# A change to a kernel

A Trainium2 kernel in raw Bass. Each change is traced through the code before it is run; then its result is given, and at the end why.

## The inputs

From the reference program:

~~~python
kernel_name = 'mk_adj_ffn_d1_adj_r2_360ab9'
_drawn_inputs = setup_inputs
def setup_inputs(seed: int=0):
    np.random.seed(seed)
    _w = jnp.asarray
    def _rec_inputs():
        import jax
        import jax.numpy as jnp
        _gk = jax.random.key(seed)
        x = -0.0002928 + 1 * jax.random.normal(jax.random.fold_in(_gk, 1), (128, 128, 128), jnp.float32)
        _a = jax.random.bernoulli(jax.random.fold_in(_gk, 2), 0.125, (128, 128, 128))
        _a = jnp.logical_or(_a, jnp.swapaxes(_a, -1, -2))
        _a = jnp.logical_or(_a, jnp.eye(128, dtype=bool))
        _af = _a.astype(jnp.float32)
        _af = _af * jax.random.uniform(jax.random.fold_in(_gk, 3), (128, 128, 128), jnp.float32, 0.05, 1)
        adj = _af
        return (x, adj)
    x, adj = _rec_inputs()
    def _L0_gnn_setup():
        import jax, jax.numpy as jnp
        import numpy as np
        B, N, F_IN, F_OUT = (8, 1024, 128, 128)
        key = jax.random.key(seed)
        k1, k2, k3, k4 = jax.random.split(key, 4)
        node_features = jax.random.normal(k1, (B, N, F_IN), dtype=jnp.float32)
        adj_matrix = jax.random.uniform(k2, (B, N, N), dtype=jnp.float32)
        lim = 1.0 / np.sqrt(F_IN)
        W = jax.random.uniform(k3, (F_OUT, F_IN), minval=-lim, maxval=lim, dtype=jnp.float32)
        b = jax.random.uniform(k4, (F_OUT,), minval=-lim, maxval=lim, dtype=jnp.float32)
        return {'node_features': node_features, 'adj_matrix': adj_matrix, 'W': W, 'b': b}
    _L0_gnn_all = _L0_gnn_setup()
    _L0_gnn_in = {k: v for k, v in _L0_gnn_all.items() if k in ('W', 'b')}
    del _L0_gnn_all
    def _L0_ffn_setup():
        import jax, jax.numpy as jnp
        import numpy as np
        C = 128
        HID = 512
        E = 8
        TEMP = 1.0
        key = jax.random.key(seed)
        ks = jax.random.split(key, 7)
        x = jax.random.normal(ks[0], (8, 8192, C), dtype=jnp.float32)
        W1 = jax.random.normal(ks[1], (C, HID), dtype=jnp.float32) * 0.02
        b1 = jnp.zeros((HID,), dtype=jnp.float32)
        Wg = jax.random.normal(ks[2], (HID, E), dtype=jnp.float32) * 0.02
        bg = jnp.zeros((E,), dtype=jnp.float32)
        Wd = jax.random.normal(ks[3], (E, HID, C), dtype=jnp.float32) * 0.02
        bd = jnp.zeros((E, C), dtype=jnp.float32)
        return {'x': x, 'W1': W1, 'b1': b1, 'Wg': Wg, 'bg': bg, 'Wd': Wd, 'bd': bd}
    _L0_ffn_all = _L0_ffn_setup()
    _L0_ffn_in = {k: v for k, v in _L0_ffn_all.items() if k in ('W1', 'b1', 'Wg', 'bg', 'Wd', 'bd')}
    del _L0_ffn_all
    return {'x': x, 'adj': adj, 'L0_gnn_W': _L0_gnn_in['W'], 'L0_gnn_b': _L0_gnn_in['b'], 'L0_ffn_W1': _L0_ffn_in['W1'], 'L0_ffn_b1': _L0_ffn_in['b1'], 'L0_ffn_Wg': _L0_ffn_in['Wg'], 'L0_ffn_bg': _L0_ffn_in['bg'], 'L0_ffn_Wd': _L0_ffn_in['Wd'], 'L0_ffn_bd': _L0_ffn_in['bd']}
def setup_inputs(seed=0):
    import zlib
    import numpy as np
    out = dict(_drawn_inputs(seed))
    spreads = {'L0_ffn_b1': (0.0, 0.8), 'L0_ffn_bg': (0.0, 0.432), 'L0_ffn_bd': (0.0, 0.587)}
    factors = {'L0_ffn_W1': 5.062, 'L0_ffn_Wg': 4.886, 'L0_ffn_Wd': 6.693}
    for name, (base, spread) in spreads.items():
        noise = np.random.default_rng([zlib.crc32(name.encode()), seed]).standard_normal(out[name].shape)
        drawn = base * np.exp(spread * noise) if base else spread * noise
        out[name] = jnp.asarray(drawn.astype(out[name].dtype))
    for name, factor in factors.items():
        out[name] = (out[name] * factor).astype(out[name].dtype)
    return out
~~~

## The kernel

This version passes the check below. Parts that the changes do not touch are left out, as marked.

~~~python
from contextlib import ExitStack
import concourse.bass as bass
from concourse import mybir
ALU = mybir.AluOpType
ACT = mybir.ActivationFunctionType
AX_X = mybir.AxisListType.X
F32 = mybir.dt.float32
F32R = mybir.dt.float32r
BF16 = mybir.dt.bfloat16
I32 = mybir.dt.int32
P = 128
GRAPHS = 128
TOKENS = GRAPHS * P
D = 128
HID = 512
HC = HID // P
E = 8
T = 4
GROUPS = GRAPHS // T
GT = T * P
EPS = 1e-5
ROW = D + 3 + E
C_MEAN, C_RSTD, C_TOK, C_BELOW = D, D + 1, D + 2, D + 3
REGION = TOKENS + P
TILES = TOKENS // P + E
QUADS = TILES // T
DVE_TILES = 3
UA, UB = 6, 6
class Step:
    def __init__(self, unroll, k, c):
        self.n = unroll * k + c
        self.slot, self.slot2, self.slot3 = c % unroll, c % 2, c % 3
        self.nth = k + c // unroll
        self.fixed = isinstance(k, int)
def moe_gnn_kernel(nc, x, adj, gnn_w, gnn_b, w1, b1, wg, bg, wd, bd, out):
    with ExitStack() as ctx:
        def sb(name, shape, dt=F32):
            return ctx.enter_context(nc.sbuf_tensor(name, shape, dt))
        def bank(name, shape=(P, 512), dt=F32):
            return ctx.enter_context(nc.psum_tensor(name, list(shape), dt))
        def sem(name):
            return ctx.enter_context(nc.semaphore(name))
        table = nc.dram_tensor("table", [E * REGION + P, ROW], F32).ap()
        ident = sb("ident", [P, P])
        earlier = sb("earlier", [P, P], BF16)
        ones = sb("ones", [P, P], BF16)
        first_wins = sb("first_wins", [P, T, E])
        seed_tok = sb("seed_tok", [P, T], I32)
        group_tokens = sb("group_tokens", [P, T])
        minus_half = sb("minus_half", [P, 2 * T])
        pace = sb("pace", [1, 1])
        pace_out = sb("pace_out", [1, UB])
        gnn_w_sb = sb("gnn_w_sb", [P, D])
        gnn_wt = sb("gnn_wt", [P, D])
        gnn_b_row = sb("gnn_b_row", [1, D])
        gnn_b_rest = sb("gnn_b_rest", [1, 2, D])
        gnn_b_part = sb("gnn_b_part", [1, 3, T, D], BF16)
        gnn_b3 = sb("gnn_b3", [3, GT], BF16)
        w1_sb = sb("w1_sb", [P, HID])
        w1_hi = sb("w1_hi", [P, HID], F32R)
        w1_lo = sb("w1_lo", [P, HID], F32R)
        b1_col = sb("b1_col", [P, HC])
        wg_sb = sb("wg_sb", [P, HC, 32])
# ... lines 64 to 72 stand in the diff
        bn = sb("bn", [P, 2 * T, 6])
        m_sum = sb("m_sum", [P, 2 * T])
        m_diff = sb("m_diff", [P, 2 * T])
        m_sq = sb("m_sq", [P, 2 * T])
        m_between = sb("m_between", [P, 2 * T])
        m_within = sb("m_within", [P, 2 * T])
        mean1 = sb("mean1", [P, T])
        shift1 = sb("shift1", [P, T])
        deg = sb("deg", [P, 2, T])
        pow_in = sb("pow_in", [P, 3 * T])
        pow_out = sb("pow_out", [P, 2 * T])
        dinv = sb("dinv", [P, 2, T])
        xhat = sb("xhat", [P, T, D])
        xhat_t = sb("xhat_t", [P, GT])
        adj_t = sb("adj_t", [P, T, P])
        feats = sb("feats", [P, T, D])
        agg = sb("agg", [P, T, D])
        rows = sb("rows", [P, UA, T, ROW])
        x2hat = sb("x2hat", [P, T, D])
        x2hat_hi = sb("x2hat_hi", [P, 2, GT], F32R)
        x2hat_lo = sb("x2hat_lo", [P, 2, GT], F32R)
        hidden = sb("hidden", [P, 2, HC, GT])
        logits_t = sb("logits_t", [P, GT])
        logit = sb("logit", [P, T, E])
        top = sb("top", [P, T])
        cand = sb("cand", [P, T, E])
        best = sb("best", [P, T])
        chosen = sb("chosen", [P, T, E], BF16)
        base = sb("base", [P, E])
        place = sb("place", [P, T, E])
        place_own = sb("place_own", [P, T, E])
# ... lines 104 to 126 stand in the diff
        tanh_half = sb("tanh_half", [P, T, E])
        soft = sb("soft", [P, T, E])
        soft_r = sb("soft_r", [P, T, E])
        soft_sum = sb("soft_sum", [P, T])
        denom = sb("denom", [P, T])
        prob = sb("prob", [P, 2, T])
        yhat = sb("yhat", [P, T, D])
        yhat_hi = sb("yhat_hi", [P, 2, GT], F32R)
        yhat_lo = sb("yhat_lo", [P, 2, GT], F32R)
        result = sb("result", [P, UB, T, D])
        token = sb("token", [P, UB, T], I32)
        ps_x = bank("ps_x")
        ps_a = bank("ps_a")
        ps_f = bank("ps_f")
        ps_u = bank("ps_u")
        ps_h = [bank("ps_h0"), bank("ps_h1")]
        ps_g = bank("ps_g")
        ps_r = bank("ps_r")
        partial_ps = ps_r[:].rearrange("p (t c e) -> p t e c", t=T, c=HC)[:, :, 0:E]
        rank_ps = ps_r[:, 64:64 + (T + 1) * E].rearrange("p (t e) -> p t e", t=T + 1)
        ps_y = [ps_a, ps_f, ps_u, ps_g]
        gnn_in = sem("gnn_in")
        gnn_b_step = sem("gnn_b_step")
        gnn_b_in = sem("gnn_b_in")
        ffn_in = sem("ffn_in")
        experts_in = sem("experts_in")
        const_pool = sem("const_pool")
# ... lines 154 to 159 stand in the diff
        a_load = [sem(f"a_load{s}") for s in range(UA)]
        at_ps = sem("at_ps")
        at_sb = sem("at_sb")
        moment_step = sem("moment_step")
        stat = sem("stat")
        pow1 = sem("pow1")
        pow2 = sem("pow2")
        deg_ok = sem("deg_ok")
        dinv_ok = sem("dinv_ok")
        xhat_ok = sem("xhat_ok")
        xhat_act = sem("xhat_act")
        shift1_ok = sem("shift1_ok")
        xt_ps = sem("xt_ps")
        xt_sb = sem("xt_sb")
        f_ps = sem("f_ps")
        f_sb = sem("f_sb")
        u_ps = sem("u_ps")
        agg_ok = sem("agg_ok")
        x1_ok = sem("x1_ok")
        x2hat_ok = sem("x2hat_ok")
        x2t_ps = sem("x2t_ps")
# ... lines 181 to 192 left out
        numbered = sem("numbered")
        scattered = [sem(f"scattered{s}") for s in range(UA)]
        tab_step = sem("tab_step")
        tab_ok = sem("tab_ok")
        fill_ok = sem("fill_ok")
        fill_in = sem("fill_in")
        b_load = [sem(f"b_load{s}") for s in range(UB)]
# ... lines 200 to 210 left out
        res_ok = sem("res_ok")
        stored = [sem(f"stored{s}") for s in range(UB)]
        block = ctx.enter_context(nc.Block())
        def after(eng, s, n):
            if not (isinstance(n, int) and n <= 0):
                eng.wait_ge(s, n)
# ... lines 217 to 219 left out
        A_FIRST, A_LOOP, A_END = -1, 5, GROUPS - 3
        B_LOOP, B_END = 5, QUADS - 5
        assert (A_END - A_LOOP) % UA == 0 and (B_END - B_LOOP) % UB == 0
        def phase_a(eng, body):
            for c in range(A_FIRST, A_LOOP):
                body(0, c)
            with eng.Fori(0, (A_END - A_LOOP) // UA) as k:
                for j in range(UA):
                    body(k, A_LOOP + j)
            for c in range(A_END, GROUPS + 4):
                body(0, c)
        def phase_b(eng, body):
            for c in range(-1, B_LOOP):
                body(0, c)
            with eng.Fori(0, (B_END - B_LOOP) // UB) as k:
                for j in range(UB):
                    body(k, B_LOOP + j)
            for c in range(B_END, QUADS + 1):
                body(0, c)
        def group(k, c):
            if isinstance(k, int) and not 0 <= c < GROUPS:
                return None
            return Step(UA, k, c)
        def quad(k, c):
            if isinstance(k, int) and not 0 <= c < QUADS:
                return None
            return Step(UB, k, c)
        def fill(eng, experts):
            eng.wait_ge(fill_ok, 1)
# ... lines 249 to 254 stand in the diff
                after(sp, x1_ok, g.n - UA + 1)
                sp.dma_start(x_in[:, g.slot], x_view[bass.ds(g.n, 1)].rearrange("a p t f -> (a p) t f")
                             ).then_inc(x_load[g.slot], 16)
                after(sp, at_ps, g.n - UA + 1)
                sp.dma_start(adj_in[:, g.slot], adj_view[bass.ds(g.n, 1)].rearrange("a p t f -> (a p) t f")
# ... lines 260 to 289 stand in the diff
            pool.memset(bg_col[:], 0.0).then_inc(const_pool, 1)
            pool.memset(minus_half[:], -0.5)
            pool.memset(bn[:], 0.0)
            pool.memset(pow_in[:], 1.0)
            pool.memset(group_tokens[:], float(GT))
            pool.memset(pace[:], 0.0)
            pool.memset(ident[:], 0.0)
            pool.memset(earlier[:], 1.0)
            pool.memset(ones[:], 1.0)
            pool.memset(wg_sb[:], 0.0)
# ... lines 300 to 306 stand in the diff
            pool.wait_ge(const_pool, 2)
            pool.affine_select(out=ident[:], in_=ident[:], compare_op=ALU.not_equal, fill=1.0, base=0,
                               pattern=[[-1, P]], channel_multiplier=1)
            pool.affine_select(out=earlier[:], in_=earlier[:], compare_op=ALU.is_gt, fill=0.0, base=0,
# ... lines 311 to 318 stand in the diff
                after(pool, xhat_ok, g.n)
                pool.tensor_tensor(pow_out[:], pow_in[:, T:3 * T], minus_half[:], ALU.pow).then_inc(pow1, 1)
            def powers2(g):
                pool.wait_ge(stat, g.n + 3)
                pool.tensor_tensor(rows[:, g.slot, :, C_RSTD], pow_in[:, 0:T], minus_half[:, 0:T], ALU.pow
                                   ).then_inc(pow2, 1)
            def scatter(g):
                pool.wait_ge(row_ok, g.n + 1)
                after(pool, numbered, g.n)
                if not (g.fixed and g.n == GROUPS - 1):
                    pool.tensor_tensor(rows[:, (g.slot + 1) % UA, :, C_TOK], rows[:, g.slot, :, C_TOK],
                                       group_tokens[:], ALU.add).then_inc(numbered, 1)
                for t in range(T):
                    pool.indirect_dma_start(table, bass.IndirectOffsetOnAxis(ap=index[:, g.slot, t:t + 1], axis=0),
                                            rows[:, g.slot, t], None).then_inc(scattered[g.slot], 16)
            def body(k, c):
                if g := group(k, c + 1):
                    powers1(g)
                if g := group(k, c - 1):
# ... lines 338 to 343 stand in the diff
                pool.wait_ge(res_ok, T * (q.n + 1))
                after(pool, paced, q.n)
                pool.tensor_tensor(pace_out[:, q.slot:q.slot + 1], pace[:], pace[:], ALU.add).then_inc(paced, 1)
                for t in range(T):
                    pool.indirect_dma_start(
                        out_rows, bass.IndirectOffsetOnAxis(
                            ap=token[:, q.slot, t:t + 1], axis=0),
                        result[:, q.slot, t], None, bounds_check=last_token, oob_is_err=False,
                    ).then_inc(stored[q.slot], 16)
            def body(k, c):
                if q := quad(k, c - 1):
                    store(q)
            phase_b(pool, body)
            for s in range(UB):
                pool.wait_ge(stored[s], 16 * T * len(range(s, QUADS, UB)))
        @block.tensor
        def _(pe):
            pe.wait_ge(const_pool, 3)
            pe.wait_ge(gnn_in, 16 * 2)
            pe.transpose(ps_f[:, 0:P], gnn_w_sb[:], ident[:]).then_inc(wt_ps, 1)
# ... lines 364 to 371 left out
            def adj_transposes(g):
                pe.wait_ge(a_load[g.slot], 16 * (g.nth + 1))
                pe.wait_ge(xt_sb, g.n + 1)
                for t in range(T):
                    last = pe.transpose(ps_a[:, t * P:(t + 1) * P], adj_in[:, g.slot, t], ident[:])
                last.then_inc(at_ps, 1)
            def features(g):
                pe.wait_ge(xt_sb, g.n + 1)
                if g.fixed and g.n == 0:
                    pe.wait_ge(gnn_b_in, 16 * 3)
                after(pe, f_sb, g.n)
                pe.matmul(ps_f[:], ones[0:3, :], gnn_b3[:], start=True, stop=False, skip_group_check=True)
                for t in range(T):
                    last = pe.matmul(ps_f[:, t * D:(t + 1) * D], xhat_t[:, t * P:(t + 1) * P], gnn_wt[:],
                                     start=False, stop=(t == T - 1), skip_group_check=True)
                last.then_inc(f_ps, 1)
            def aggregate(g):
# ... lines 389 to 391 left out
                for t in range(T):
                    last = pe.matmul(ps_u[:, t * D:(t + 1) * D], adj_t[:, t], feats[:, t], start=True, stop=True)
# ... lines 394 to 400 left out
            def hidden_chunk(g, c):
# ... lines 402 to 406 left out
                after(pe, h_sb, HC * g.n + c - 1)
# ... lines 408 to 412 left out
            def gate(g):
                pe.wait_ge(h_sb, HC * (g.n + 1))
                if g.fixed and g.n == 0:
                    pe.wait_ge(const_pool, 4)
                after(pe, lt_sb, g.n)
                for c in range(HC):
                    last = pe.matmul(ps_g[32 * c:32 * c + 32], wg_sb[:, c], hidden[:, 0, c], start=True, stop=True)
# ... lines 420 to 426 left out
            def ranks(g):
                pe.wait_ge(chosen_ok, g.n + 1)
                pe.matmul(rank_ps[:, 0:T], earlier[:], chosen[:], start=True, stop=False, skip_group_check=True)
                for t in range(T):
                    n = T - t
                    last = pe.matmul(rank_ps[:, t + 1:T + 1], ones[:],
                                     chosen[:, t:t + 1].to_broadcast([P, n, E]), start=False, stop=(t == T - 1),
                                     skip_group_check=True)
                last.then_inc(rank_ok, 1)
            def body(k, c):
# ... lines 437 to 439 left out
                if cur:
                    adj_transposes(cur)
                if three:
                    gate(three)
                if cur:
                    features(cur)
                if three:
                    logits(three)
                if two:
                    hidden_chunk(two, 0)
                    hidden_chunk(two, 1)
                if cur:
                    aggregate(cur)
                if three:
                    ranks(three)
                if two:
                    hidden_chunk(two, 2)
                if nxt:
                    xhat_transposes(nxt)
                if two:
# ... lines 460 to 466 stand in the diff
                after(pe, ylo_sb, q.n)
                for t in range(T):
                    last = pe.transpose(ps_x[:, t * P:(t + 1) * P], yhat[:, t], ident[:])
                last.then_inc(yt_ps, 1)
            def hidden_b(q, c):
                if c == 0:
                    pe.wait_ge(yhi_sb, q.n + 1)
                    pe.wait_ge(ylo_sb, q.n + 1)
                after(pe, bh_sb, HC * q.n + c - 1)
                w = slice(c * P, (c + 1) * P)
                pe.matmul(ps_h[c % 2][:], w1_hi[:, w], yhat_hi[:, q.slot2], start=True, stop=False)
                pe.matmul(ps_h[c % 2][:], w1_hi[:, w], yhat_lo[:, q.slot2], start=False, stop=False)
# ... lines 479 to 485 stand in the diff
                after(pe, res_ok, T * (q.n - 1) + t + 1)
                pe.matmul(ps_y[t][:, 0:D], ones[0:3, :], bd3[:, bass.ds(col, D)], start=True, stop=False)
                for c in range(HC):
                    last = pe.matmul(ps_y[t][:, 0:D], hidden[:, q.slot2, c, t * P:(t + 1) * P],
                                     wd_sb[:, c, bass.ds(col, D)], start=False, stop=(c == HC - 1))
                last.then_inc(y_ps, 1)
            def body(k, c):
                prev, cur, nxt = quad(k, c - 1), quad(k, c), quad(k, c + 1)
                if cur:
                    hidden_b(cur, 0)
                if prev:
                    col0 = expert_column(prev, 0)
                if nxt:
                    yhat_transposes(nxt)
                if cur:
                    hidden_b(cur, 1)
                if prev:
                    col1 = expert_column(prev, 1)
                    expert(prev, 0, col0)
                    expert(prev, 1, col1)
                if cur:
                    hidden_b(cur, 2)
                if prev:
                    expert(prev, 2, expert_column(prev, 2))
                if cur:
                    hidden_b(cur, 3)
                if prev:
                    expert(prev, 3, expert_column(prev, 3))
            phase_b(pe, body)
        @block.scalar
        def _(act):
            act.dma_start(gnn_w_sb[:], gnn_w).then_inc(gnn_in, 16)
            act.dma_start(gnn_b_row[:], gnn_b.rearrange("(a f) -> a f", a=1)).then_inc(gnn_in, 16)
            act.dma_start(w1_sb[:], w1).then_inc(ffn_in, 16)
# ... lines 520 to 535 stand in the diff
                for t in range(DVE_TILES, T):
                    last = act.activation(xhat[:, t], x_in[:, g.slot, t], ACT.Identity, bias=shift1[:, t:t + 1],
                                          scale=pow_out[:, t:t + 1])
                last.then_inc(xhat_act, 1)
            def xhat_copy(g):
                act.wait_ge(xt_ps, g.n + 1)
                after(act, f_ps, g.n)
                act.copy(xhat_t[:], ps_a[:]).then_inc(xt_sb, 1)
            def adj_copy(g):
                act.wait_ge(at_ps, g.n + 1)
                after(act, u_ps, g.n)
                act.copy(adj_t[:].rearrange("p t m -> p (t m)"), ps_a[:]).then_inc(at_sb, 1)
            def feats_copy(g):
                act.wait_ge(f_ps, g.n + 1)
                act.wait_ge(dinv_ok, g.n + 1)
                after(act, u_ps, g.n)
                for t in range(T):
                    last = act.activation(feats[:, t], ps_f[:, t * D:(t + 1) * D], ACT.Copy,
                                          scale=dinv[:, g.slot2, t:t + 1])
                last.then_inc(f_sb, 1)
            def relu(g):
                act.wait_ge(u_ps, g.n + 1)
                after(act, x1_ok, g.n)
                for t in range(T):
                    last = act.activation(agg[:, t], ps_u[:, t * D:(t + 1) * D], ACT.Relu,
                                          scale=dinv[:, g.slot2, t:t + 1])
                last.then_inc(agg_ok, 1)
            def x2_copy(g):
                act.wait_ge(x2t_ps, g.n + 1)
                after(act, h_ps, HC * (g.n - 1))
                act.copy(x2hat_hi[:, g.slot2], ps_x[:]).then_inc(x2hi_sb, 1)
            def gelu(g, c):
                act.wait_ge(h_ps, HC * g.n + c + 1)
                if g.fixed and g.n == 0 and c == 0:
                    act.wait_ge(ffn_in, 16 * 4)
# ... lines 571 to 576 left out
            def body(k, c):
                nxt, cur, two, three = (group(k, c + d) for d in (1, 0, -2, -3))
                if two:
                    x2_copy(two)
                if cur:
                    adj_copy(cur)
                if three:
                    logits_copy(three)
                if cur:
                    feats_copy(cur)
                if two:
                    gelu(two, 0)
                    gelu(two, 1)
                if nxt:
                    normalize1(nxt)
                if cur:
                    relu(cur)
                if two:
                    gelu(two, 2)
                if nxt:
                    xhat_copy(nxt)
                if two:
# ... lines 599 to 604 stand in the diff
                act.copy(yhat_hi[:, q.slot2], ps_x[:]).then_inc(yhi_sb, 1)
            def gelu_b(q, c):
                act.wait_ge(bh_ps, HC * q.n + c + 1)
                after(act, y_ps, T * (q.n - 1))
                act.activation(hidden[:, q.slot2, c], ps_h[c % 2][:], ACT.Gelu, bias=b1_col[:, c:c + 1]
                               ).then_inc(bh_sb, 1)
            def tanh(q):
                act.wait_ge(b_load[q.slot], 16 * T * (q.nth + 1))
                after(act, prob_ok, q.n)
                act.activation(tanh_half[:], rows_b[:, q.slot, :, C_BELOW:C_BELOW + E], ACT.Tanh, scale=0.5
                               ).then_inc(tanh_ok, 1)
            def body(k, c):
                cur, nxt = quad(k, c), quad(k, c + 1)
                if cur:
                    gelu_b(cur, 0)
                if nxt:
                    yhat_copy(nxt)
                if cur:
                    tanh(cur)
                if cur:
                    gelu_b(cur, 1)
# ... lines 626 to 629 left out
        def _(dve):
            dve.wait_ge(const_pool, 2)
            dve.tensor_copy(rows[:, 0, :, C_TOK], seed_tok[:])
            dve.tensor_copy(tile_no[:], tile_no_i[:])
            dve.tensor_scalar(base[:], region_i[:], float(P), None, ALU.mult)
            dve.tensor_scalar(region0[:], region_i[:], float(P), None, ALU.mult).then_inc(v1_setup, 1)
            dve.wait_ge(v1_setup, 1)
            dve.tensor_scalar(filler[:, C_TOK:C_TOK + 1], base[:, 0:1], 0.0, float(TOKENS),
                              ALU.mult, ALU.add).then_inc(v1_setup, 1)
            dve.wait_ge(wt_ps, 1)
            dve.tensor_copy(gnn_wt[:], ps_f[:, 0:P]).then_inc(wt_sb, 1)
            dve.wait_ge(gnn_in, 16 * 2)
            rest = [gnn_b_row[:], gnn_b_rest[:, 0], gnn_b_rest[:, 1]]
            for part in range(3):
                if part:
                    dve.wait_ge(gnn_b_step, 2 * part)
                dve.tensor_copy(gnn_b_part[:, part], rest[part].rearrange("a (t f) -> a t f", t=1).to_broadcast(
                    [1, T, D])).then_inc(gnn_b_step, 1)
                if part < 2:
                    dve.wait_ge(gnn_b_step, 2 * part + 1)
                    dve.tensor_tensor(rest[part + 1], rest[part], gnn_b_part[:, part, 0], ALU.subtract
                                      ).then_inc(gnn_b_step, 1)
            def split_w1():
                dve.wait_ge(ffn_in, 16 * 4)
                dve.tensor_copy(w1_hi[:], w1_sb[:]).then_inc(const_dve, 1)
# ... lines 655 to 670 stand in the diff
                dve.tensor_tensor(x2hat_lo[:, g.slot2], ps_x[:], x2hat_hi[:, g.slot2].bitcast(F32), ALU.subtract
                                  ).then_inc(x2lo_sb, 1)
            def statistics(far, one, four, n):
                def x1_tile(t):
                    if one:
                        return dve.bn_stats(bn[:, t], rows[:, one.slot, t, 0:D])
                if far:
                    dve.wait_ge(x_load[far.slot], 16 * (far.nth + 1))
                    for t in range(T):
                        last = dve.bn_stats(bn[:, T + t], x_in[:, far.slot, t])
                if one:
                    dve.wait_ge(agg_ok, one.n + 1)
                    after(dve, scattered[one.slot], 16 * T * one.nth)
                    dve.tensor_tensor(rows[:, one.slot, :, 0:D], agg[:], x_in[:, one.slot], ALU.add).then_inc(x1_ok, 1)
                if four:
                    dve.wait_ge(rank_ok, four.n + 1)
                    dve.tensor_tensor(place[:], rank_ps[:, 0:T], base[:].rearrange("p (a e) -> p a e", a=1
                                      ).to_broadcast([P, T, E]), ALU.add).then_inc(place_step, 1)
                if one:
                    dve.wait_ge(x1_ok, one.n + 1)
                x1_tile(0)
                if four:
                    dve.wait_ge(place_step, 2 * four.n + 1)
                    dve.tensor_tensor(place_own[:], place[:], chosen[:], ALU.mult).then_inc(place_step, 1)
                    dve.tensor_tensor(base[:], base[:], rank_ps[:, T], ALU.add)
                x1_tile(1)
                if four:
                    dve.wait_ge(place_step, 2 * four.n + 2)
                    with nc.allow_low_precision("whole numbers below 2^24, seven of eight are zero"):
                        dve.tensor_reduce(index[:, four.slot], place_own[:], AX_X, ALU.add).then_inc(row_ok, 1)
# ... lines 701 to 713 left out
                dve.tensor_tensor(m_diff[:], even[:, :, 1], odd[:, :, 1], ALU.subtract)
                dve.tensor_tensor(m_sq[:], even[:, :, 2], odd[:, :, 2], ALU.add).then_inc(moment_step, 1)
                dve.wait_ge(moment_step, 3 * n + 2)
                dve.scalar_tensor_tensor(m_between[:], m_diff[:], 0.25, m_diff[:], ALU.mult, ALU.mult)
                dve.tensor_scalar(m_within[:], m_sq[:], 1.0 / D, EPS, ALU.mult, ALU.add).then_inc(moment_step, 1)
                if far:
                    dve.tensor_scalar(mean1[:], m_sum[:, T:2 * T], 0.5, None, ALU.mult)
                if one:
                    after(dve, pow2, one.n)
                    dve.tensor_scalar(rows[:, one.slot, :, C_MEAN], m_sum[:, 0:T], 0.5, None, ALU.mult)
                dve.wait_ge(moment_step, 3 * n + 3)
                dve.tensor_tensor(pow_in[:, 0:2 * T], m_within[:], m_between[:], ALU.add).then_inc(stat, 1)
            def normalize2(g, first, end):
                if first == 0:
                    dve.wait_ge(pow2, g.n + 1)
                    after(dve, x2t_ps, g.n)
                for t in range(first, end):
                    r = rows[:, g.slot, t]
                    last = dve.tensor_scalar(x2hat[:, t], r[:, 0:D], r[:, C_MEAN:C_MEAN + 1], r[:, C_RSTD:C_RSTD + 1],
                                             ALU.subtract, ALU.mult)
                if end == T:
                    last.then_inc(x2hat_ok, 1)
            def degrees(g):
                dve.wait_ge(a_load[g.slot], 16 * (g.nth + 1))
                after(dve, dinv_ok, g.n - 1)
                dve.tensor_reduce(deg[:, g.slot2], adj_in[:, g.slot], AX_X, ALU.add).then_inc(deg_ok, 1)
            def choose_and_normalize(three, nxt, one):
                def normalize_tile(t):
                    if nxt:
                        last = dve.tensor_scalar(xhat[:, t], x_in[:, nxt.slot, t], mean1[:, t:t + 1],
                                                 pow_out[:, t:t + 1], ALU.subtract, ALU.mult)
                        if t == DVE_TILES - 1:
                            last.then_inc(xhat_ok, 1)
                if three:
                    below = rows[:, three.slot, :, C_BELOW:C_BELOW + E]
# ... lines 749 to 752 left out
                if nxt:
                    dve.wait_ge(pow1, nxt.n + 1)
                    after(dve, agg_ok, nxt.n - 1)
                    dve.scalar_tensor_tensor(dinv[:, nxt.slot2], deg[:, nxt.slot2], 0.0, pow_out[:, T:2 * T], ALU.not_equal,
                                             ALU.mult).then_inc(dinv_ok, 1)
                    after(dve, xhat_act, nxt.n)
                    dve.scalar_tensor_tensor(shift1[:], mean1[:], -1.0, pow_out[:, 0:T], ALU.mult, ALU.mult
                                             ).then_inc(shift1_ok, 1)
                    after(dve, xt_ps, nxt.n)
                if three:
                    dve.wait_ge(choose_step, 5 * three.n + 2)
                    dve.tensor_tensor(below, logit[:], top[:].rearrange("p (t a) -> p t a", a=1).to_broadcast(
                        [P, T, E]), ALU.subtract).then_inc(choose_step, 1)
                normalize_tile(0)
                if three:
                    dve.wait_ge(choose_step, 5 * three.n + 3)
                    dve.scalar_tensor_tensor(cand[:], below, 0.0, first_wins[:], ALU.is_equal, ALU.mult
# ... lines 770 to 773 left out
                    dve.tensor_reduce(best[:], cand[:], AX_X, ALU.max).then_inc(choose_step, 1)
                for t in range(2, DVE_TILES):
                    normalize_tile(t)
                if one:
                    normalize2(one, 0, 1)
                if three:
                    dve.wait_ge(choose_step, 5 * three.n + 5)
                    after(dve, place_step, 2 * three.n)
                    dve.tensor_tensor(chosen[:], cand[:], best[:].rearrange("p (t a) -> p t a", a=1).to_broadcast(
                        [P, T, E]), ALU.is_equal).then_inc(chosen_ok, 1)
                if one:
                    normalize2(one, 1, T)
            def body(k, c):
                far, nxt, one, two, three, four = (group(k, c + d) for d in (2, 1, -1, -2, -3, -4))
                if isinstance(k, int) and c == A_FIRST:
                    degrees(nxt)
                statistics(nxt, one, four, Step(UA, k, c + 1).n)
                if two:
                    low2(two)
                if far:
                    degrees(far)
# ... lines 795 to 801 stand in the diff
            def link(ins):
                steps[0] += 1
                ins.then_inc(tab_step, 1)
# ... lines 805 to 823 stand in the diff
            link(dve.tensor_scalar(tile_row[:], tile_r2[:], float(E * REGION), None, ALU.min))
            link(dve.tensor_scalar(tile_col[:], tile_e[:], float(E - 1), float(D), ALU.min, ALU.mult))
            dve.engine_nop().then_inc(tab_ok, 1)
            def normalize_b(q):
                dve.wait_ge(b_load[q.slot], 16 * T * (q.nth + 1))
                after(dve, yt_ps, q.n)
                for t in range(T):
                    r = rows_b[:, q.slot, t]
                    last = dve.tensor_scalar(yhat[:, t], r[:, 0:D], r[:, C_MEAN:C_MEAN + 1], r[:, C_RSTD:C_RSTD + 1],
                                             ALU.subtract, ALU.mult)
                last.then_inc(yhat_ok, 1)
            def low_part(q):
                dve.wait_ge(yhi_sb, q.n + 1)
                dve.tensor_tensor(yhat_lo[:, q.slot2], ps_x[:], yhat_hi[:, q.slot2].bitcast(F32), ALU.subtract
                                  ).then_inc(ylo_sb, 1)
            def probability(q):
                dve.wait_ge(tanh_ok, q.n + 1)
                dve.tensor_scalar(soft[:], tanh_half[:], -1.0, 1.0, ALU.mult, ALU.add).then_inc(prob_step, 1)
                dve.wait_ge(prob_step, 4 * q.n + 1)
                dve.reciprocal(soft_r[:], soft[:]).then_inc(prob_step, 1)
# ... lines 844 to 846 left out
                dve.tensor_scalar(denom[:], soft_sum[:], 2.0, -float(E), ALU.mult, ALU.add).then_inc(prob_step, 1)
                dve.wait_ge(prob_step, 4 * q.n + 4)
                dve.reciprocal(prob[:, q.slot2], denom[:]).then_inc(prob_ok, 1)
            def results(q, t):
                dve.wait_ge(y_ps, T * q.n + t + 1)
                if t == 0:
                    dve.wait_ge(prob_ok, q.n + 1)
                    after(dve, stored[q.slot], 16 * T * q.nth)
                    dve.tensor_copy(token[:, q.slot], rows_b[:, q.slot, :, C_TOK])
                dve.scalar_tensor_tensor(result[:, q.slot, t], ps_y[t][:, 0:D], prob[:, q.slot2, t:t + 1],
                                         rows_b[:, q.slot, t, 0:D], ALU.mult, ALU.add).then_inc(res_ok, 1)
# ... lines 858 to 876 left out
def kernel(**inputs):
# ... lines 878 to 887 left out
    result = nc.dram_tensor("out_0_dram", (GRAPHS, P, D), F32, kind="ExternalOutput").ap()
# ... lines 889 to 891 left out
~~~

## The check

Each version is built for the chip and then run in the instruction-level simulator with its race detector on. The run must end, and the outputs must be finite and agree with the reference within bounds. A version can fail by a data race, a semaphore race, a deadlock, NaN or inf, wrong values, a read of memory that it has not written, or a refusal by the build. The simulator fills memory that was never written with NaN and refuses most reads of bytes that still belong to an earlier tile.

## Change 1, to the kernel above

~~~diff
--- before.py
+++ after.py
@@ -64,9 +64,9 @@
         wg_in = sb("wg_in", [P, HC, E])
         bg_col = sb("bg_col", [P, 1])
         wd_sb = sb("wd_sb", [P, HC, E * D])
-        bd_row = sb("bd_row", [1, E * D])
-        bd_rest = sb("bd_rest", [1, E * D])
-        bd_part = sb("bd_part", [1, 3, E * D], BF16)
+        bd_in_sb = sb("bd_in_sb", [P, E])
+        bd_rest = sb("bd_rest", [P, 2, E])
+        bd_part = sb("bd_part", [P, 3, E], BF16)
         bd3 = sb("bd3", [3, E * D], BF16)
         x_in = sb("x_in", [P, UA, T, D])
         adj_in = sb("adj_in", [P, UA, T, P])
@@ -104,23 +104,23 @@
         index = sb("index", [P, UA, T], I32)
         region_i = sb("region_i", [P, E], I32)
         region0 = sb("region0", [P, E])
-        count_f = sb("count_f", [1, E])
-        count_i = sb("count_i", [1, E], I32)
-        ntile_i = sb("ntile_i", [1, E], I32)
-        ntile_f = sb("ntile_f", [1, E])
-        upto = sb("upto", [1, E, E])
-        ntile_upto = sb("ntile_upto", [1, E, E])
-        last_tile = sb("last_tile", [1, E])
-        jump = sb("jump", [1, E])
-        tile_no_i = sb("tile_no_i", [1, TILES], I32)
-        tile_no = sb("tile_no", [1, TILES])
-        passed = sb("passed", [1, TILES, E])
-        jumped = sb("jumped", [1, TILES, E])
-        tile_e = sb("tile_e", [1, TILES])
-        tile_r = sb("tile_r", [1, TILES])
-        tile_r2 = sb("tile_r2", [1, TILES])
-        tile_col = sb("tile_col", [1, TILES], I32)
-        tile_row = sb("tile_row", [1, TILES], I32)
+        count_f = sb("count_f", [T, E])
+        count_i = sb("count_i", [T, E], I32)
+        ntile_i = sb("ntile_i", [T, E], I32)
+        ntile_f = sb("ntile_f", [T, E])
+        upto = sb("upto", [T, E, E])
+        ntile_upto = sb("ntile_upto", [T, E, E])
+        last_tile = sb("last_tile", [T, E])
+        jump = sb("jump", [T, E])
+        tile_no_i = sb("tile_no_i", [T, QUADS], I32)
+        tile_no = sb("tile_no", [T, QUADS])
+        passed = sb("passed", [T, QUADS, E])
+        jumped = sb("jumped", [T, QUADS, E])
+        tile_e = sb("tile_e", [T, QUADS])
+        tile_r = sb("tile_r", [T, QUADS])
+        tile_r2 = sb("tile_r2", [T, QUADS])
+        tile_col = sb("tile_col", [T, QUADS], I32)
+        tile_row = sb("tile_row", [T, QUADS], I32)
         fill_row = sb("fill_row", [1, E], I32)
         filler = sb("filler", [P, ROW])
         rows_b = sb("rows_b", [P, UB, T, ROW])
@@ -154,6 +154,8 @@
         const_dve = sem("const_dve")
         wt_ps = sem("wt_ps")
         wt_sb = sem("wt_sb")
+        bd_here = sem("bd_here")
+        bd_step = sem("bd_step")
         bd_in = sem("bd_in")
         v1_setup = sem("v1_setup")
         x_load = [sem(f"x_load{s}") for s in range(UA)]
@@ -249,6 +251,16 @@
             for e in experts:
                 r = eng.value_load(fill_row[0:1, e:e + 1], min_val=0, max_val=E * REGION - P)
                 eng.dma_start(table[bass.ds(r, P)], filler[:]).then_inc(fill_in, 16)
+        def table_written(eng):
+            eng.wait_ge(fill_in, 16 * (1 + E))
+            for s in range(UA):
+                eng.wait_ge(scattered[s], 16 * T * len(range(s, GROUPS, UA)))
+        def tile_start(eng, n, t):
+            return eng.value_load(tile_row[t:t + 1, bass.ds(n, 1)], min_val=0, max_val=E * REGION)
+        def load_tiles(eng, q, tiles):
+            for t in tiles:
+                r = tile_start(eng, q.n, t)
+                eng.dma_start(rows_b[:, q.slot, t], table[bass.ds(r, P)]).then_inc(b_load[q.slot], 16)
         @block.sync
         def _(sp):
             def load_group(g):
@@ -260,30 +272,37 @@
                              ).then_inc(a_load[g.slot], 16)
             load_group(Step(UA, 0, 0))
             load_group(Step(UA, 0, 1))
+            sp.wait_ge(gnn_b_step, 5)
+            for part in range(3):
+                sp.dma_start(gnn_b3[part:part + 1], gnn_b_part[:, part].rearrange("a t f -> a (t f)")
+                             ).then_inc(gnn_b_in, 16)
             def body(k, c):
                 if g := group(k, c + 3):
                     load_group(g)
+                if isinstance(k, int) and c == 1:
+                    sp.dma_start(bd_in_sb[:], bd.rearrange("e (q j) -> (e q) j", j=E)).then_inc(bd_here, 16)
+                    for h in range(HC):
+                        sp.dma_start(wd_sb[:, h].rearrange("p (e o) -> p e o", e=E),
+                                     wd[:, h * P:(h + 1) * P].rearrange("e p o -> p e o")).then_inc(experts_in, 16)
             phase_a(sp, body)
-            sp.wait_ge(v1_setup, 7)
+            sp.wait_ge(bd_step, 5)
             for part in range(3):
                 sp.dma_start(bd3[part:part + 1], bd_part[:, part]).then_inc(bd_in, 16)
             sp.dma_start(table[E * REGION:E * REGION + P], filler[:]).then_inc(fill_in, 16)
             fill(sp, range(E // 2))
-            sp.wait_ge(fill_in, 16 * (1 + E))
-            for s in range(UA):
-                sp.wait_ge(scattered[s], 16 * T * len(range(s, GROUPS, UA)))
             sp.wait_ge(tab_ok, 1)
-            def load_quad(q):
-                after(sp, res_ok, T * (q.n - UB + 1))
-                for t in range(T):
-                    r = sp.value_load(tile_row[0:1, bass.ds(T * q.n + t, 1)], min_val=0, max_val=E * REGION)
-                    sp.dma_start(rows_b[:, q.slot, t], table[bass.ds(r, P)]).then_inc(b_load[q.slot], 16)
-            for n in range(UB):
-                load_quad(Step(UB, 0, n))
+            first = [tile_start(sp, 0, t) for t in range(T // 2)]
+            table_written(sp)
+            for t in range(T // 2):
+                sp.dma_start(rows_b[:, 0, t], table[bass.ds(first[t], P)]).then_inc(b_load[0], 16)
+            load_tiles(sp, Step(UB, 0, 1), range(T // 2))
+            for n in range(2, UB):
+                load_tiles(sp, Step(UB, 0, n), range(T))
             def body(k, c):
                 q = quad(k, c + UB - 1)
                 if q and not (q.fixed and q.n < UB):
-                    load_quad(q)
+                    sp.wait_ge(res_ok, T * (q.n - UB + 1))
+                    load_tiles(sp, q, range(T))
             phase_b(sp, body)
         @block.gpsimd
         def _(pool):
@@ -300,7 +319,7 @@
             pool.memset(upto[:], 1.0)
             pool.memset(filler[:], 0.0)
             pool.iota(region_i[:], [[REGION // P, E]], base=0, channel_multiplier=0)
-            pool.iota(tile_no_i[:], [[1, TILES]], base=0, channel_multiplier=0)
+            pool.iota(tile_no_i[:], [[T, QUADS]], base=0, channel_multiplier=1)
             pool.iota(seed_tok[:], [[P, T]], base=0, channel_multiplier=1)
             pool.iota(first_wins[:], [[0, T], [-1, E]], base=E, channel_multiplier=0,
                       allow_small_or_imprecise_dtypes=True).then_inc(const_pool, 1)
@@ -311,8 +330,6 @@
                                pattern=[[1, P]], channel_multiplier=-1)
             pool.affine_select(out=upto[:], in_=upto[:], compare_op=ALU.is_ge, fill=0.0, base=0,
                                pattern=[[1, E], [-1, E]], channel_multiplier=0).then_inc(const_pool, 1)
-            pool.wait_ge(ffn_in, 16 * 4)
-            pool.tensor_copy(wg_sb[:, :, 0:E], wg_in[:]).then_inc(const_pool, 1)
             def powers1(g):
                 pool.wait_ge(stat, g.n + 1)
                 after(pool, xhat_act, g.n)
@@ -338,6 +355,9 @@
                     powers2(g)
                 if g := group(k, c - 4):
                     scatter(g)
+                if isinstance(k, int) and c == 0:
+                    pool.wait_ge(ffn_in, 16 * 4)
+                    pool.tensor_copy(wg_sb[:, :, 0:E], wg_in[:]).then_inc(const_pool, 1)
             phase_a(pool, body)
             last_token = pool.to_reg(TOKENS - 1)
             def store(q):
@@ -460,7 +480,7 @@
                     hidden_chunk(two, 3)
             phase_a(pe, body)
             pe.wait_ge(bd_in, 48)
-            pe.wait_ge(experts_in, 16 * (1 + HC))
+            pe.wait_ge(experts_in, 16 * HC)
             pe.wait_ge(tab_ok, 1)
             def yhat_transposes(q):
                 pe.wait_ge(yhat_ok, q.n + 1)
@@ -479,7 +499,7 @@
                 pe.matmul(ps_h[c % 2][:], w1_lo[:, w], yhat_hi[:, q.slot2], start=False, stop=True
                           ).then_inc(bh_ps, 1)
             def expert_column(q, t):
-                return pe.value_load(tile_col[0:1, bass.ds(T * q.n + t, 1)], min_val=0, max_val=(E - 1) * D)
+                return pe.value_load(tile_col[t:t + 1, bass.ds(q.n, 1)], min_val=0, max_val=(E - 1) * D)
             def expert(q, t, col):
                 if t == 0:
                     pe.wait_ge(bh_sb, HC * (q.n + 1))
@@ -520,16 +540,8 @@
             act.dma_start(b1_col[:], b1.rearrange("(c p) -> p c", p=P), allow_slow_non_contiguous=True
                           ).then_inc(ffn_in, 16)
             act.dma_start(wg_in[:], wg.rearrange("(c p) e -> p c e", p=P)).then_inc(ffn_in, 16)
-            act.wait_ge(gnn_b_step, 5)
-            for part in range(3):
-                act.dma_start(gnn_b3[part:part + 1], gnn_b_part[:, part].rearrange("a t f -> a (t f)")
-                              ).then_inc(gnn_b_in, 16)
             act.wait_ge(const_pool, 1)
             act.dma_start(bg_col[0:E], bg.rearrange("(e a) -> e a", a=1)).then_inc(ffn_in, 16)
-            act.dma_start(bd_row[:], bd.rearrange("(a e) c -> a (e c)", a=1)).then_inc(experts_in, 16)
-            for c in range(HC):
-                act.dma_start(wd_sb[:, c].rearrange("p (e o) -> p e o", e=E),
-                              wd[:, c * P:(c + 1) * P].rearrange("e p o -> p e o")).then_inc(experts_in, 16)
             def normalize1(g):
                 act.wait_ge(shift1_ok, g.n + 1)
                 after(act, xt_ps, g.n)
@@ -599,6 +611,12 @@
                     gelu(two, 3)
             phase_a(act, body)
             fill(act, range(E // 2, E))
+            act.wait_ge(tab_ok, 1)
+            first = [tile_start(act, 0, t) for t in range(T // 2, T)]
+            table_written(act)
+            for t in range(T // 2, T):
+                act.dma_start(rows_b[:, 0, t], table[bass.ds(first[t - T // 2], P)]).then_inc(b_load[0], 16)
+            load_tiles(act, Step(UB, 0, 1), range(T // 2, T))
             def yhat_copy(q):
                 act.wait_ge(yt_ps, q.n + 1)
                 after(act, bh_ps, HC * (q.n - 1))
@@ -655,16 +673,16 @@
                 dve.wait_ge(const_dve, 1)
                 dve.tensor_tensor(w1_lo[:], w1_sb[:], w1_hi[:].bitcast(F32), ALU.subtract).then_inc(const_dve, 1)
             def split_bd():
-                dve.wait_ge(experts_in, 16 * (1 + HC))
-                dve.tensor_copy(bd_part[:, 0], bd_row[:]).then_inc(v1_setup, 1)
-                dve.wait_ge(v1_setup, 3)
-                dve.tensor_tensor(bd_rest[:], bd_row[:], bd_part[:, 0], ALU.subtract).then_inc(v1_setup, 1)
-                dve.wait_ge(v1_setup, 4)
-                dve.tensor_copy(bd_part[:, 1], bd_rest[:]).then_inc(v1_setup, 1)
-                dve.wait_ge(v1_setup, 5)
-                dve.tensor_tensor(bd_row[:], bd_rest[:], bd_part[:, 1], ALU.subtract).then_inc(v1_setup, 1)
-                dve.wait_ge(v1_setup, 6)
-                dve.tensor_copy(bd_part[:, 2], bd_row[:]).then_inc(v1_setup, 1)
+                dve.wait_ge(bd_here, 16)
+                rest = [bd_in_sb[:], bd_rest[:, 0], bd_rest[:, 1]]
+                for part in range(3):
+                    if part:
+                        dve.wait_ge(bd_step, 2 * part)
+                    dve.tensor_copy(bd_part[:, part], rest[part]).then_inc(bd_step, 1)
+                    if part < 2:
+                        dve.wait_ge(bd_step, 2 * part + 1)
+                        dve.tensor_tensor(rest[part + 1], rest[part], bd_part[:, part], ALU.subtract
+                                          ).then_inc(bd_step, 1)
             def low2(g):
                 dve.wait_ge(x2hi_sb, g.n + 1)
                 after(dve, h_ps, HC * (g.n - 1))
@@ -795,7 +813,7 @@
                 choose_and_normalize(three, nxt, one)
                 if isinstance(k, int) and c == 0:
                     split_w1()
-                if isinstance(k, int) and c == GROUPS:
+                if isinstance(k, int) and c == 1:
                     split_bd()
             phase_a(dve, body)
             steps = [0]
@@ -805,19 +823,19 @@
                 dve.wait_ge(tab_step, steps[0])
             dve.wait_ge(row_ok, GROUPS)
             dve.tensor_copy(fill_row[:], base[0:1, :]).then_inc(fill_ok, 1)
-            link(dve.tensor_tensor(count_f[:], base[0:1, :], region0[0:1, :], ALU.subtract))
+            link(dve.tensor_tensor(count_f[:], base[0:T, :], region0[0:T, :], ALU.subtract))
             link(dve.tensor_scalar(count_i[:], count_f[:], float(P - 1), None, ALU.add))
             link(dve.tensor_scalar(ntile_i[:], count_i[:], P.bit_length() - 1, None, ALU.logical_shift_right))
             link(dve.tensor_copy(ntile_f[:], ntile_i[:]))
             link(dve.tensor_tensor(ntile_upto[:], upto[:], ntile_f[:].rearrange("p (a e) -> p a e", a=1).to_broadcast(
-                [1, E, E]), ALU.mult))
+                [T, E, E]), ALU.mult))
             link(dve.tensor_scalar(jump[:], ntile_f[:], -float(P), float(REGION), ALU.mult, ALU.add))
             link(dve.tensor_reduce(last_tile[:], ntile_upto[:], AX_X, ALU.add))
-            link(dve.tensor_tensor(passed[:], tile_no[:].rearrange("p (j a) -> p j a", a=1).to_broadcast([1, TILES, E]),
-                                   last_tile[:].rearrange("p (a e) -> p a e", a=1).to_broadcast([1, TILES, E]),
+            link(dve.tensor_tensor(passed[:], tile_no[:].rearrange("p (j a) -> p j a", a=1).to_broadcast([T, QUADS, E]),
+                                   last_tile[:].rearrange("p (a e) -> p a e", a=1).to_broadcast([T, QUADS, E]),
                                    ALU.is_ge))
             link(dve.tensor_tensor(jumped[:], passed[:], jump[:].rearrange("p (a e) -> p a e", a=1).to_broadcast(
-                [1, TILES, E]), ALU.mult))
+                [T, QUADS, E]), ALU.mult))
             link(dve.tensor_reduce(tile_e[:], passed[:], AX_X, ALU.add))
             link(dve.tensor_reduce(tile_r[:], jumped[:], AX_X, ALU.add))
             link(dve.scalar_tensor_tensor(tile_r2[:], tile_no[:], float(P), tile_r[:], ALU.mult, ALU.add))
~~~

### Trace

1. Hunks in diff order.
 - Declarations: `bd_row` goes, `bd_in_sb [P,E]` comes; `bd_rest` is [P,2,E] and `bd_part` [P,3,E] BF16.
 - The count and tile tables grow from one partition to T=4, and TILES columns become QUADS.
 - New semaphores are `bd_here` and `bd_step`.
 - New helpers are `table_written`, `tile_start` and `load_tiles`.
 - sync: issues the `gnn_b3` DMAs; loads `bd` and `wd` at c==1; waits `bd_step` 5; splits the first quad loads with scalar.
 - gpsimd: iota `[[T, QUADS]]` with multiplier 1; the `wg_sb` copy moves to c==0 of phase A.
 - tensor: waits `experts_in` 16*HC; `tile_col` is indexed [t, n].
 - scalar: loses the gnn_b3, bd and wd DMAs; gains tiles 2 and 3 of quads 0 and 1.
 - vector: `split_bd` is rewritten and moves from c==GROUPS to c==1; the table arithmetic runs on T partitions.

2. Does `bd` keep its order? `bd.rearrange("e (q j) -> (e q) j", j=E)` with C=128 gives j=8 and q=16, so 8*16=128 rows of 8. Row p=16e+q, column j, is flat element 8p+j = 128e+8q+j, which is e*D+c. The strides 128 and 8 merge, since 16*8=128. The later DMA writes `bd3[part:part+1]`, 1024 bf16 on one partition, from `bd_part[:, part]`, [128,8]. Both hold 1024 elements of one dtype, and in source order element 8p+j lands at column 8p+j. The source partition is dim 0 and steps one row. The two sides differ in shape though not in count. The Trainium skill does not say whether the builder wants equal shapes, so this stays a small open risk.

3. `split_bd` chain by hand. The wait on `bd_here` 16 has one DMA behind it. Copy part 0 makes `bd_step` 1; wait 1; subtract makes 2; wait 2; copy makes 3; wait 3; subtract makes 4; wait 4; copy makes 5. Every dependent VectorE pair has a wait. `rest[part + 1]`, `rest[part]` and `bd_part[:, part]` are all [128,8]. sync waits for 5 before reading `bd_part`, and nothing rewrites it. The three writes fill `bd3` rows 0, 1 and 2; `pe.wait_ge(bd_in, 48)` covers them.

4. Can VectorE at c==1 block for ever on `bd_here`? sync first issues groups 0 and 1, then waits `gnn_b_step` 5. That count comes from VectorE setup, which needs `const_pool` 2, `wt_ps` 1 and `gnn_in` 32. PE needs `const_pool` 3 and `gnn_in`, whose DMAs head the scalar queue. None of these needs sync. sync then runs c=-1, 0, 1, loading groups 2, 3 and 4. For group 4 `after(sp, x1_ok, -1)` emits no wait, and the `at_ps` one likewise. The `bd` DMA therefore goes out unconditionally. Phase A's prologue is range(-1, 5), so c==1 occurs once with integer k; the tail starts at 29. The blocks on both engines fire once.

5. The removed `v1_setup` counts. It formerly reached 7; the printed increments now give 2, and the one printed wait left is `v1_setup` 1. But sync's wait for 7 also covered the `filler` write, which makes `v1_setup` 2. Is `table[...] <- filler` still ordered? sync waits `bd_step` 5, incremented by VectorE instructions queued behind the filler write. The PSUM page calls VectorE's queue strict FIFO, and an engine-attached increment fires on completion. The kernel takes the same guarantee from `last.then_inc` after several writes. Moreover, VectorE has crossed many cross-engine waits by c==1. The filler edge survives through that later increment.

6. The moved `wg_sb` copy. Pool increments `const_pool` to 1, 2, 3 in setup, and the copy makes 4. The memset of `wg_sb` precedes the increment to 2, on which Pool itself waits. PE's `gate(0)` waits 4 at its c=3. Pool at c=0 first runs `powers1(1)`, needing `stat` 2, `xhat_act` 1 and `xhat_ok` 1; all concern groups 0 and 1, which PE handles without `gate(0)`. Then `ffn_in` 64 comes from w1, b1, wg and bg on scalar, the last behind `const_pool` 1 only. No cycle forms.

7. `gnn_b3` is filled by three sync DMAs after `gnn_b_step` 5, the count the old wait used; `features(0)` waits 48. `experts_in` now gets four wd DMAs = 64, equal to `16 * HC`. `wd_sb` has no other printed writer, and PE reads it in phase B, after that wait.

8. Are partitions 0 to 3 of `base` equal? `base` adds `rank_ps[:, T]`. Only the `ones` matmuls reach column T: t=0 covers 1:5, t=3 covers 4:5. The first matmul with start clears the bank's bits, so t=0 overwrites column T and the rest add. An all-ones stationary gives each partition the same total. `region_i` has channel_multiplier=0, and `upto` is memset over its new shape with a partition-free select. Partitions agree.

9. Tile numbers: pattern step T=4 with multiplier 1 gives 4n+t. Partition 0 holds 0, 4, ..., 132; partition 3 holds 3, ..., 135; TILES=136 and QUADS=34. Old index `T * q.n + t` equals new [t, q.n] for n=0, 5, 33. The broadcasts are [4,8,8] and [4,34,8] with operands to match. `link` still waits after every step, and `engine_nop` makes `tab_ok` after the last. The [T, ...] operands start at partition 0, so no cross-quadrant VectorE input arises. `value_load` from partition t is a sequencer read; the Trainium skill gives no restriction on it.

10. First loads. sync takes quad 0 tiles 0, 1, quad 1 tiles 0, 1 and quads 2 to 5 whole; scalar takes tiles 2, 3 of quads 0 and 1. `b_load[0]` and `b_load[1]` each reach 2*16+2*16=64, and consumers wait for 64, the full sum. Could a slot reuse mix counts? Quad 6 in slot 0 waits `res_ok` 4, which follows `results(0, 3)` and so `b_load[0]` 64. Quad 7 waits 8, after quad 1. In the loop c=5 gives quad 6k+10, slot 4, nth k+1, wait 4*(6k+5). The last loop c is 28, quad 33; the tail starts at 29 and asks for 34 and up, None. Each quad is loaded once.

11. Table reads against writes. Both queues run `table_written` before any table read: `fill_in` 16*9=144 from one spare plus eight experts, and every `scattered[s]` at its final value. Only addresses are fetched earlier, after `tab_ok`. Scalar has issued its own fills before waiting; sync issues its share after `fill_ok` without needing scalar beyond phase A. `tab_ok` depends on VectorE's chain, not on these loads. No DRAM race and no hang appears.

12. Space: the three bd buffers fall from 14336 to 144 bytes per partition, and `passed` from 4352 to 1088. SBUF use shrinks.

13. Weighing. The riskiest new access is scalar's read of the table beside sync's; `table_written(act)` closes it. Residual doubt lies in the [1,1024] against [128,8] DMA and in `value_load` off partition 0, neither shown illegal. The forecast is that the version will pass.

Verdict before the run: it passes the check (chance of passing: 86 in 100).

### Result

The version passed the check.

## Why change 1 passed

A near version failed with a data race:

~~~text
RaceCondition: Single-core race (core 0)
WRITE(out_0_dram) without proper synchronization with prior op WRITE(out_0_dram) that updates stored0 to 16, but this WRITE only waited on stored0 >= 0. Both are SDMA packets (numbered per (queue, engine) ring, over the whole run, in the order their producers registered them): prior is packet #128 on SWDGE queue 0 (qPoolDynamic) engine 0; current is packet #129 on SWDGE queue 0 (qPoolDynamic) engine 0: same ring (engine 0), but no packet from #128 up to (not including) #129 carries DMB or WB, and a bit on the later packet itself orders nothing before it. Remedy: DMB or WB on the earlier packet [cut]
[cut]
~~~

From that version to this one:

~~~diff
--- before.py
+++ after.py
@@ -320,5 +320,5 @@
             pool.memset(filler[:], 0.0)
             pool.iota(region_i[:], [[REGION // P, E]], base=0, channel_multiplier=0)
-            pool.iota(tile_no_i[:], [[T, QUADS]], base=0, channel_multiplier=0)
+            pool.iota(tile_no_i[:], [[T, QUADS]], base=0, channel_multiplier=1)
             pool.iota(seed_tok[:], [[P, T]], base=0, channel_multiplier=1)
             pool.iota(first_wins[:], [[0, T], [-1, E]], base=E, channel_multiplier=0,
~~~

The easiest place to break is the new table layout. `tile_start` and `expert_column` now read row `t`, column `q.n`, so partition `t` must describe tile 4n+t. The line `pool.iota(tile_no_i[:], [[T, QUADS]], base=0, channel_multiplier=1)` gives that: partition 0 holds 0, 4, ..., 132 and partition 3 holds 3, ..., 135, together the 136 old tile numbers. The rest of the chain is equal on the four partitions, because the `ones` matmuls give `rank_ps[:, T]` the same total everywhere and `region_i` does not vary by partition.

In the near version the multiplier is 0, so all four partitions hold 4n. The four table reads of a quad then fetch the same 128 table rows, and `token[:, q.slot, t]` repeats the same token numbers. The four scatters in `store` write the same rows of `out_0_dram` with no wait between them. The message shows this: two writes, `stored0` reaching 16, the later one having waited only on `stored0 >= 0`. It names no instructions; the pair is likely the t=0 and t=1 scatters of quad 0. That three tiles in four would never be processed follows from the code; not run.

The deciding rule comes from the code: the scatters of one quad need disjoint tokens. That one queue alone does not order the writes of two such DMAs is in the message and on the Trainium skill's DMA page.

The trace in hindsight. The forecast was right. Step 9 decided it by working out 4n+t for each partition, with step 8 showing the other inputs equal on partitions 0 to 3. The trace did not follow the tile numbers on to the output scatters, where the near version's race appears. The pass settles, for the build and the simulator, the two doubts left open: the `[1, 1024]` from `[128, 8]` DMA of step 2 and `value_load` off partition 0 of step 9. Neither was run on a chip. Step 7 rested on `wd_sb` having no writer in left-out lines.

To carry over. When a one-partition index table is spread over several partitions, evaluate the generating iota for each partition and check that the union equals the old list. Then check that DMA scatters left unordered against each other still get disjoint rows.
